# A change to a kernel

A Trainium2 kernel in Tile for eight cores. Each change is traced through the code before it is run; then its result is given, and at the end why.

## The inputs

From the reference program:

~~~python
kernel_name = 'mk_seq_postln_d1_jaxref_r4_3b8f8a'
~~~

The reference program's inputs, by name, type and shape, before any split over the cores:

~~~text
L0_attn_hidden_states: bfloat16 [8, 512, 512]
L0_attn_in_proj_w: bfloat16 [2048, 512]
L0_attn_conv_w: bfloat16 [1024, 4]
L0_attn_conv_b: bfloat16 [1024]
L0_attn_x_proj_w: bfloat16 [64, 1024]
L0_attn_dt_proj_w: bfloat16 [1024, 32]
L0_attn_dt_proj_b: bfloat16 [1024]
L0_attn_A_log: bfloat16 [1024, 16]
L0_attn_D: bfloat16 [1024]
L0_attn_out_proj_w: bfloat16 [512, 1024]
L0_ffn_gate_w: bfloat16 [8, 512]
L0_ffn_expert_w: bfloat16 [8, 512, 512]
L0_ffn_expert_b: bfloat16 [8, 512]
~~~

## The kernel

This version passes the check below.

~~~python
from concourse import mybir
import concourse.bass as bass
F32 = mybir.dt.float32
BF = mybir.dt.bfloat16
FH = mybir.dt.float16
AF = mybir.ActivationFunctionType
ALU = mybir.AluOpType
AX = ("core_a", "core_b", "hbm")
T = 128
NCH = 4
M = 8
NS = 16
NG = NCH * M * 4
NPE = 8
def input_shard_spec():
    return {
        "L0_attn_hidden_states": (AX, None, None),
        "L0_ffn_expert_w": (AX, None, None),
        "L0_attn_out_proj_w": (None, AX),
    }
def kernel(tc, ins, outs):
    nc = tc.nc
    PS = bass.MemoryType.PSUM
    g = {k.split("_", 2)[2] if k.startswith("L0_attn") or k.startswith("L0_ffn") else k: v for k, v in ins.items()}
    hid, w_in, conv_w, conv_b = g["hidden_states"], g["in_proj_w"], g["conv_w"], g["conv_b"]
    w_x, w_dt, b_dt, A_log, D_, w_o = g["x_proj_w"], g["dt_proj_w"], g["dt_proj_b"], g["A_log"], g["D"], g["out_proj_w"]
    gate_w, ew, eb = g["gate_w"], g["expert_w"], g["expert_b"]
    out = outs[0]
    groups = [list(range(8))]
    NPM = 4
    from contextlib import ExitStack
    with ExitStack() as st:
        pool = lambda name, bufs, **k: st.enter_context(tc.tile_pool(name=name, bufs=bufs, **k))
        cst = pool("cst", 1)
        stg = pool("stg", 2)
        wk = pool("wk", 2)
        wk1 = pool("wk1", 1)
        wk3 = pool("wk3", 3)
        dr = pool("dr", 2, space=bass.MemoryType.DRAM)
        pA = pool("pA", 1, space=PS)
        pB = pool("pB", 7 - 1 - NPM, space=PS)
        pY = pool("pY", 1, space=PS)
        pM = pool("pM", NPM, space=PS)
        st.enter_context(tc.manual_schedule(engines=None))
        x_sb = cst.tile([128, NCH, 512], BF, name="x_sb")
        ident = cst.tile([128, 128], BF, name="ident")
        identh = cst.tile([128, 128], FH, name="identh")
        ones = cst.tile([128, T], BF, name="ones")
        cw16 = cst.tile([128, M, 5], BF, name="cw16")
        cw = cst.tile([128, M, 5], F32, name="cw")
        smallw = wk3.tile([128, 2048], BF, name="h")
        xpn = smallw[:, 0:1024]
        dtn = smallw[:, 1024:2048].rearrange("p (m k) -> p m k", m=M)
        al = cst.tile([128, M, NS], BF, name="al")
        A32 = cst.tile([128, M, NS], F32, name="A32")
        D16 = cst.tile([128, M], BF, name="D16")
        gwn = wk3.tile([128, 512], BF, name="te")
        ebp = cst.tile([128, 512], BF, name="ebp")
        bias1 = cst.tile([128, 1], F32, name="bias1")
        g16 = cst.tile([128, 128], BF, name="g16")
        wT = cst.tile([128, 4, 2048], BF, name="wT")
        wall = cst.tile([128, 8, 5, 512], BF, name="wall")
        Dw = cst.tile([128, M, 5, 128], BF, name="Dw")
        DA = cst.tile([128, M, NPE, 128], BF, name="DA")
        DD = cst.tile([128, M, 128], BF, name="DD")
        xpT = cst.tile([128, M, 128], BF, name="xpT")
        dtT = cst.tile([128, 1024], BF, name="dtT")
        gwT = cst.tile([128, 4, 128], BF, name="gwT")
        xin = cst.tile([128, M, 3 + T], FH, name="xin")
        hl = cst.tile([128, M, NS], BF, name="hl")
        NDA = 8
        dAb = [cst.tile([128, 4, T], F32, name=f"dA{i}") for i in range(NDA)]
        wxs = stg.tile([128, 8, 512], BF, name="stg")
        wzs = stg.tile([128, 8, 512], BF, name="stg")
        nc.sync.dma_start(out=x_sb[:, 0, :], in_=hid[0, 0:128, :])
        def ld_wx(i):
            nc.sync.dma_start(out=wxs[:, 2 * i:2 * i + 2, :], in_=w_in[256 * i:256 * i + 256, :].rearrange("(m p) k -> p m k", p=128))
        ld_wx(0)
        nc.sync.dma_start(out=cw16[:, :, 0:4], in_=conv_w[:, :].rearrange("(m p) k -> p m k", p=128))
        nc.sync.dma_start(out=cw16[:, :, 4:5], in_=conv_b[:].rearrange("(m p o) -> p m o", p=128, o=1))
        ld_wx(1)
        ld_wx(2)
        nc.sync.dma_start(out=al[:], in_=A_log[:, :].rearrange("(m p) n -> p m n", p=128))
        ld_wx(3)
        nc.gpsimd.memset(ident[:], 1.0)
        nc.gpsimd.affine_select(out=ident[:], in_=ident[:], pattern=[[-1, 128]], compare_op=ALU.is_equal, fill=0.0, base=0, channel_multiplier=1)
        nc.gpsimd.memset(bias1[:], 1.0)
        nc.gpsimd.affine_select(out=bias1[:], in_=bias1[:], pattern=[[0, 1]], compare_op=ALU.is_equal, fill=0.0, base=-32, channel_multiplier=1)
        nc.vector.memset(smallw[:], 0.0)
        nc.vector.memset(ones[:], 1.0)
        nc.vector.memset(gwn[:], 0.0)
        nc.vector.memset(ebp[:], 0.0)
        nc.vector.memset(g16[:], 0.0)
        for i in range(NDA):
            nc.vector.memset(dAb[i][:, :, 0:1], 0.0)
        nc.sync.dma_start(out=xpn[0:32, :], in_=w_x[0:32, :])
        nc.sync.dma_start(out=xpn[64:80, :], in_=w_x[48:64, :])
        nc.sync.dma_start(out=xpn[96:112, :], in_=w_x[32:48, :])
        nc.sync.dma_start(out=dtn[:, :, 0:32], in_=w_dt[:, :].rearrange("(m p) k -> p m k", p=128))
        nc.sync.dma_start(out=dtn[:, :, 32:33], in_=b_dt[:].rearrange("(m p o) -> p m o", p=128, o=1))
        for i in range(2):
            nc.sync.dma_start(out=wzs[:, 4 * i:4 * i + 4, :], in_=w_in[1024 + 512 * i:1536 + 512 * i, :].rearrange("(m p) k -> p m k", p=128))
        nc.sync.dma_start(out=D16[:], in_=D_[:].rearrange("(m p) -> p m", p=128))
        nc.sync.dma_start(out=x_sb[:, 1:4, :], in_=hid[0, 128:512, :].rearrange("(c p) k -> p c k", p=128))
        nc.sync.dma_start(out=gwn[0:8, :], in_=gate_w[:, :])
        alt = [0]
        only = {"p": None}
        def pmt(dt=F32, shape=(4, 128)):
            if only["p"]:
                p, nm = only["p"]
                return p.tile([128, *shape], dt, name=nm)
            if wide[0]:
                alt[0] = (alt[0] + 1) % 7
                p, nm = [(pM, "pm"), (pB, "pb"), (pM, "pm"), (pA, "pa"), (pM, "pm"), (pB, "pb"), (pM, "pm")][alt[0]]
                return p.tile([128, *shape], dt, name=nm)
            return pM.tile([128, *shape], dt, name="pm")
        wide = [True]
        def acopy(d, s):
            nc.scalar.copy(d, s)
        def vcopy(d, s):
            nc.vector.tensor_copy(d, s)
        def transpose4(dst, srcs, ev, dt=BF):
            p = pmt(dt)
            for j, s in enumerate(srcs):
                nc.tensor.transpose(p[:, j, :], s, (ident if dt == BF else identh)[:])
            ev(dst, p[:])
        def load_exp_ln(sid=6):
            nc.scalar.add_instruction(mybir.InstLoadActFuncSet(name=nc.get_next_instruction_name(), act_func_set_id=sid, engine=mybir.EngineType.Activation))
        def prep_w(half, m, ev):
            src = wzs if half else wxs
            mm = half * 8 + m
            transpose4(wT[:, :, mm * 128:(mm + 1) * 128], [src[:, m, kt * 128:(kt + 1) * 128] for kt in range(4)], ev)
        def prep_Dw(hf):
            for m, k in [(m, k) for m in range(hf * 4, hf * 4 + 4) for k in range(4)] + [(m, 4) for m in range(hf * 4, hf * 4 + 4)]:
                if True:
                    nc.vector.tensor_scalar(out=Dw[:, m, k, :], in0=ident[:], scalar1=cw[:, m, k:k + 1], scalar2=None, op0=ALU.mult)
        def prep_Dw_p(sl):
            n = sl.stop - sl.start
            nc.gpsimd.tensor_tensor(out=Dw[:, sl], in0=ident[:].unsqueeze(1).unsqueeze(1).to_broadcast([128, n, 5, 128]),
                                    in1=cw16[:, sl].unsqueeze(3).to_broadcast([128, n, 5, 128]), op=ALU.mult)
        def prep_xpT(hf, ev):
            transpose4(xpT[:, hf * 4:hf * 4 + 4, :], [xpn[:, (hf * 4 + j) * 128:(hf * 4 + j + 1) * 128] for j in range(4)], ev)
        def prep_dtT(hf, ev):
            transpose4(dtT[:, hf * 512:(hf + 1) * 512].rearrange("p (j d) -> p j d", j=4), [dtn[:, hf * 4 + j, :] for j in range(4)], ev)
        def prep_DA_v(m):
            for i in range(NPE):
                n = i + 4 * (i // 4)
                nc.vector.tensor_scalar(out=DA[:, m, i, :], in0=ident[:], scalar1=A32[:, m, n:n + 1], scalar2=None, op0=ALU.mult)
        def prep_DA_p(m):
            for i in range(2):
                nc.gpsimd.tensor_tensor(out=DA[:, m, 4 * i:4 * i + 4, :], in0=ident[:].unsqueeze(1).to_broadcast([128, 4, 128]),
                                        in1=A32[:, m, 8 * i:8 * i + 4].unsqueeze(2).to_broadcast([128, 4, 128]), op=ALU.mult)
        def prep_DD():
            nc.gpsimd.tensor_tensor(out=DD[:], in0=ident[:].unsqueeze(1).to_broadcast([128, M, 128]),
                                    in1=D16[:].unsqueeze(2).to_broadcast([128, M, 128]), op=ALU.mult)
        own = {}
        def own_load():
            own["n"] = stg.tile([128, 8, 512], BF, name="stg")
            nc.sync.dma_start(out=own["n"][:, 0:4, :], in_=ew[0].rearrange("(a p) k -> p a k", p=128))
            nc.sync.dma_start(out=own["n"][:, 4, :].rearrange("p (a k) -> p a k", a=4), in_=w_o[:, :].rearrange("(a p) k -> p a k", p=128))
            nc.sync.dma_start(out=ebp[0:8, :], in_=eb[:, :])
            own["t"] = stg.tile([128, 8, 512], BF, name="stg")
        def own_T(i):
            n, t = own["n"], own["t"]
            if i < 4:
                srcs = [n[:, a, i * 128:(i + 1) * 128] for a in range(4)]
            else:
                srcs = [n[:, 4, a * 128:(a + 1) * 128] for a in range(4)]
            transpose4(t[:, i, :].rearrange("p (a o) -> p a o", a=4), srcs, vcopy)
        def own_send():
            with tc.collective(replica_groups=groups, shared_outs=[wall[:]], sems=1) as cc:
                (recv,) = cc.sems
                inc = cc.remote_dma_broadcast_einops(wall[:], own["t"][:, 0:5, :], remote_sem=recv, repeat="R p a f -> S p R a f")
                cc.wait_inc(recv, inc, acquire=[wall[:]])
        def prep_gate():
            transpose4(gwT[:], [gwn[:, kt * 128:(kt + 1) * 128] for kt in range(4)], vcopy)
        S = [dict() for _ in range(NCH)]
        def pro_xT(c, ev=acopy):
            s = S[c]
            s["xT"] = wk.tile([128, 4, T], BF, name="xT")
            transpose4(s["xT"][:], [x_sb[:, c, kt * 128:(kt + 1) * 128] for kt in range(4)], ev)
            s["xin"] = xin
            if c == 0:
                nc.gpsimd.memset(xin[:, :, 0:3], 0.0)
            else:
                nc.gpsimd.tensor_copy(xin[:, :, 0:3], xin[:, :, T:T + 3])
        def mm_w(c, p, j, m):
            for kt in range(4):
                nc.tensor.matmul(p[:, j, :], wT[:, kt, m * 128:(m + 1) * 128], S[c]["xT"][:, kt, :], start=(kt == 0), stop=(kt == 3))
        def pro_in(c, i, ev=acopy):
            s = S[c]
            hf, j = i // 4, i % 4
            if j == 0:
                s["pin"] = pmt()
            mm_w(c, s["pin"], j, i)
            if j == 3:
                ev(s["xin"][:, hf * 4:hf * 4 + 4, 3:3 + T], s["pin"][:])
        def pro_conv(c, m):
            s = S[c]
            hf, j = m // 4, m % 4
            if j == 0:
                s["pc", hf] = pmt()
            p = s["pc", hf]
            for k in range(4):
                nc.tensor.matmul(p[:, j, :], Dw[:, m, k, :], s["xin"][:, m, k:k + T], start=(k == 0), stop=False)
            nc.tensor.matmul(p[:, j, :], Dw[:, m, 4, :], ones[:], start=False, stop=True)
        def pro_z(c, i):
            s = S[c]
            hf, j = i // 4, i % 4
            if j == 0:
                s["pz", hf] = pmt()
            mm_w(c, s["pz", hf], j, 8 + i)
            if i == 0:
                s["sz"] = wk.tile([128, M, T], FH, name="sz")
            if j == 3:
                acopy(s["sz"][:, hf * 4:hf * 4 + 4, :], s["pz", hf][:])
        def silu_x(c, hf):
            s = S[c]
            if hf == 0:
                s["xc"] = wk.tile([128, M, T], FH, name="xc")
            nc.scalar.activation(s["xc"][:, hf * 4:hf * 4 + 4, :], s["pc", hf][:], AF.Silu)
        def silu_z(c):
            sz = S[c]["sz"]
            nc.scalar.activation(sz[:], sz[:], AF.Silu)
        def pro_silu(c):
            silu_x(c, 0)
            silu_x(c, 1)
            silu_z(c)
            if c == 1:
                silu_z(0)
                S[0]["zdone"] = G
            load_exp_ln()
        def pro_xp(c):
            s = S[c]
            xc = s["xc"]
            p = pmt(F32, (512,))
            s["pxp"] = p
            for m in range(M):
                nc.tensor.matmul(p[:, 0:T], xpT[:, m, :], xc[:, m, :], start=(m == 0), stop=(m == M - 1))
        def pro_xp2(c):
            s = S[c]
            xc, p = s["xc"], s["pxp"]
            for m in range(M):
                nc.tensor.matmul(p[:, T:T + NS], xc[:, m, :], xpT[:, m, 96:112], start=(m == 0), stop=(m == M - 1))
            s["dtC"] = wk.tile([128, T], BF, name="dtC")
            s["BT"] = wk.tile([128, NS], F32, name="BT")
            if c == 0:
                nc.vector.tensor_scalar(out=s["dtC"][:], in0=p[:, 0:T], scalar1=bias1[:], scalar2=None, op0=ALU.add)
                nc.vector.tensor_copy(s["BT"][:], p[:, T:T + NS])
            else:
                nc.scalar.activation(s["dtC"][:], p[:, 0:T], AF.Identity, bias=bias1[:])
                nc.scalar.copy(s["BT"][:], p[:, T:T + NS])
            cd = dr.tile([NS, T], BF, name="cd")
            nc.sync.dma_start(out=cd[:], in_=s["dtC"][64:80, :])
            s["Cb"] = wk.tile([128, NS, T], BF, name="Cb")
            nc.sync.dma_start(out=s["Cb"][:], in_=cd[:].partition_broadcast(128))
        def pro_Bd(c, q):
            s = S[c]
            if q == 0:
                s["Bd"] = wk.tile([128, NS, T], BF, name="Bd")
            s["nBd"] = q + 1
            if c == 0:
                for n in range(4 * q, 4 * q + 4):
                    nc.vector.tensor_scalar(out=s["Bd"][:, n, :], in0=ident[:], scalar1=s["BT"][:, n:n + 1], scalar2=None, op0=ALU.mult)
            else:
                nc.gpsimd.tensor_tensor(out=s["Bd"][:, 4 * q:4 * q + 4, :], in0=ident[:].unsqueeze(1).to_broadcast([128, 4, 128]),
                                        in1=s["BT"][:, 4 * q:4 * q + 4].unsqueeze(2).to_broadcast([128, 4, 128]), op=ALU.mult)
        def pro_dt(c, hf):
            s = S[c]
            if hf == 0:
                s["dl"] = wk.tile([128, M, T], BF, name="dl")
            p = pmt()
            for j in range(4):
                m = hf * 4 + j
                nc.tensor.matmul(p[:, j, :], dtT[:, m * 128:(m + 1) * 128], s["dtC"][:], start=True, stop=True)
            a = wk.tile([128, 4, T], F32, name="spa")
            nc.scalar.activation(a[:], p[:], AF.Abs)
            nc.scalar.activation(a[:], a[:], AF.Exp, scale=-1.0)
            nc.scalar.activation(a[:], a[:], AF.Ln, bias=1.0)
            s["spp", hf] = (p, a)
        def pro_sp(c, hf):
            s = S[c]
            p, a = s["spp", hf]
            sl = slice(hf * 4, hf * 4 + 4)
            nc.vector.scalar_tensor_tensor(out=s["dl"][:, sl, :], in0=p[:], scalar=0.0, in1=a[:], op0=ALU.max, op1=ALU.add)
            u = wk.tile([128, 4, T], BF, name="u")
            nc.vector.tensor_tensor(out=u[:], in0=s["dl"][:, sl, :], in1=s["xc"][:, sl, :], op=ALU.mult)
            s["u", hf] = u
            if hf == 1:
                s["uready"] = True
        def pro_u(c, hf):
            s = S[c]
            if hf == 0:
                s["uT"] = wk.tile([128, 1024], BF, name="uT")
            transpose4(s["uT"][:, hf * 512:(hf + 1) * 512].rearrange("p (j d) -> p j d", j=4), [s["u", hf][:, j, :] for j in range(4)], acopy)
        def pro_da0(c):
            s = S[c]
            e = wk1.tile([128, M, NS], F32, name="e0")
            nc.gpsimd.tensor_tensor(out=e[:], in0=A32[:], in1=s["dl"][:, :, 0:1].to_broadcast([128, M, NS]), op=ALU.mult)
            s["e0"] = e
        def pro_da0b(c):
            s = S[c]
            e = s["e0"]
            s["da0"] = wk1.tile([128, M, NS], F32, name="da0")
            nc.scalar.activation(s["da0"][:], e[:], AF.Exp)
        gt = {}
        def on_pe(G):
            return G % 4 == 0 or (G % 4 == 2 and G < 3 * 32)
        def g_pa(G):
            c, m, q = G // 32, (G // 4) % 8, G % 4
            s = S[c]
            pa = pA.tile([128, 4, T], F32, name="pa")
            for j in range(4):
                nc.tensor.matmul(pa[:, j, :], DA[:, m, 2 * q + j, :], s["dl"][:, m, :], start=True, stop=True)
            s["pa", m, q] = pa
        def g_exp(G):
            c, m, q = G // 32, (G // 4) % 8, G % 4
            dA = dAb[G % NDA]
            if on_pe(G):
                nc.scalar.activation(dA[:, :, 1:], S[c]["pa", m, q][:, :, 1:], AF.Exp)
            else:
                for j in range(4):
                    n = 4 * q + j
                    nc.scalar.activation(dA[:, j, 1:], S[c]["dl"][:, m, 1:], AF.Exp, scale=A32[:, m, n:n + 1])
        def g_pb(G):
            c, m, q = G // 32, (G // 4) % 8, G % 4
            s = S[c]
            pb = pB.tile([128, 4, T], F32, name="pb")
            nc.tensor.matmul(pb[:].rearrange("p a t -> p (a t)"), s["uT"][:, m * 128:(m + 1) * 128],
                             s["Bd"][:, 4 * q:4 * q + 4, :].rearrange("p a t -> p (a t)"), start=True, stop=(c == 0))
            if c > 0:
                nc.tensor.matmul(pb[:, :, 0], ident[:], gt[c, m][:, 4 * q:4 * q + 4], start=False, stop=True)
            s["pb", m, q] = pb
        def g_gt(c, m):
            if 0 < c < NCH:
                gt[c, m] = wk3.tile([128, NS], BF, name="gt")
                nc.gpsimd.tensor_tensor(out=gt[c, m][:], in0=S[c]["da0"][:, m, :], in1=hl[:, m, :], op=ALU.mult)
        def g_scan(G):
            c, m, q = G // 32, (G // 4) % 8, G % 4
            s = S[c]
            if q == 0:
                s["h", m] = wk3.tile([128, NS, T], BF, name="h")
            nc.vector.tensor_tensor_scan(s["h", m][:, 4 * q:4 * q + 4, :].rearrange("p a t -> p (a t)"),
                                         dAb[G % NDA][:].rearrange("p a t -> p (a t)"), s["pb", m, q][:].rearrange("p a t -> p (a t)"),
                                         0.0, ALU.mult, ALU.add)
        def g_prod(G):
            c, m, q = G // 32, (G // 4) % 8, G % 4
            s = S[c]
            h = s["h", m]
            if G >= NG - 2:
                if G == NG - 2:
                    s["pr", m, 3] = wk3.tile([128, 8, T], BF, name="pr")
                eng, sl = (nc.gpsimd, slice(0, 4)) if G == NG - 2 else (nc.vector, slice(4, 8))
                eng.tensor_tensor(out=s["pr", m, 3][:, sl, :], in0=h[:, 4 * q:4 * q + 4, :], in1=s["Cb"][:, 4 * q:4 * q + 4, :], op=ALU.mult)
                return
            pr = wk3.tile([128, 8, T], BF, name="pr")
            k = 4 * (q - 1)
            nc.gpsimd.tensor_tensor(out=pr[:], in0=h[:, k:k + 8, :], in1=s["Cb"][:, k:k + 8, :], op=ALU.mult)
            s["pr", m, q] = pr
            if q == 3 and c + 1 < NCH:
                nc.gpsimd.tensor_copy(hl[:, m, :], h[:, :, T - 1])
        def g_py(G, half):
            c, m, q = G // 32, (G // 4) % 8, G % 4
            s = S[c]
            py = py4[:, m % 4, :]
            if q == 1 and half == 0:
                nc.tensor.matmul(py, DD[:, m, :], s["xc"][:, m, :], start=True, stop=False)
            for j in range(4 * half, 4 * half + 4):
                nc.tensor.matmul(py, ident[:], s["pr", m, q][:, j, :], start=False, stop=(q == 3 and j == 7))
        def g_gate(c, m):
            s = S[c]
            if m == 0:
                s["yg"] = wk.tile([128, M, T], BF, name="yg")
            nc.vector.tensor_tensor(out=s["yg"][:, m, :], in0=py4[:, m % 4, :], in1=s["sz"][:, m, :], op=ALU.mult)
        def ln_stats(src, eps=1e-5):
            st6 = wk1.tile([128, 6], F32, name="st6")
            mv = wk1.tile([128, 2], F32, name="mv")
            rs = wk.tile([128, 2], F32, name="rs")
            ve = wk.tile([128, 2], F32, name="ve")
            nc.vector.bn_stats(st6[:], src)
            nc.vector.bn_aggr(mv[:], st6[:])
            nc.vector.tensor_scalar(out=ve[:, 0:1], in0=mv[:, 1:2], scalar1=eps, scalar2=None, op0=ALU.add)
            nc.vector.tensor_scalar(out=ve[:, 1:2], in0=mv[:, 0:1], scalar1=-1.0, scalar2=None, op0=ALU.mult)
            return rs, ve
        def ln_apply(dst, src, rsve):
            rs, ve = rsve
            nc.scalar.activation(rs[:, 0:1], ve[:, 0:1], AF.Ln)
            nc.scalar.activation(rs[:, 0:1], rs[:, 0:1], AF.Exp, scale=-0.5)
            nc.scalar.activation(rs[:, 1:2], ve[:, 1:2], AF.Copy, scale=rs[:, 0:1])
            nc.scalar.activation(dst, src, AF.Identity, bias=rs[:, 1:2], scale=rs[:, 0:1])
        def epi_out(c, i):
            s = S[c]
            if i == 0:
                s["po"] = pmt(F32, (512,)) if c < NCH - 1 else pA.tile([128, 512], F32, name="pa")
                nc.tensor.matmul(s["po"][:], ident[:], x_sb[:, c, :], start=True, stop=False)
            for m in ((0, 1), (2, 3, 4), (5, 6, 7), (5,), (6,), (7,))[i]:
                nc.tensor.matmul(s["po"][:], s["yg"][:, m, :], wall[:, m, 4, :], start=False, stop=(m == M - 1))
        def epi_ln1(c):
            s = S[c]
            s["rs1"] = ln_stats(s["po"][:])
        def epi_ln1b(c):
            s = S[c]
            s["x1"] = wk.tile([128, 512], FH, name="x1")
            ln_apply(s["x1"][:], s["po"][:], s["rs1"])
        def epi_x1T(c):
            s = S[c]
            s["x1T"] = wk.tile([128, 4, T], FH, name="x1T")
            transpose4(s["x1T"][:], [s["x1"][:, kt * 128:(kt + 1) * 128] for kt in range(4)], acopy, FH)
        def epi_gate1(c):
            s = S[c]
            p = pmt(F32, (512,))
            for kt in range(4):
                nc.tensor.matmul(p[:, 0:8], s["x1T"][:, kt, :], gwT[:, kt, 0:8], start=(kt == 0), stop=(kt == 3))
            s["plg"] = p
        def epi_gate1b(c):
            s = S[c]
            p = s["plg"]
            lg = wk1.tile([128, 8], F32, name="lg")
            nc.vector.tensor_copy(lg[:], p[:, 0:8])
            t8 = wk1.tile([128, 8], F32, name="t8")
            nc.vector.max(t8[:], lg[:])
            nm = wk1.tile([128, 1], F32, name="nm")
            nc.vector.tensor_scalar(out=nm[:], in0=t8[:, 0:1], scalar1=-1.0, scalar2=None, op0=ALU.mult)
            e8 = wk1.tile([128, 8], F32, name="e8")
            s["gate"] = (lg, t8, e8, nm)
        def epi_gate1c(c):
            lg, t8, e8, nm = S[c]["gate"]
            nc.scalar.activation(e8[:], lg[:], AF.Exp, bias=nm[:])
        def epi_gate2(c):
            s = S[c]
            lg, t8, e8, nm = s["gate"]
            ge = wk.tile([128, 8], F32, name="ge")
            sm = wk1.tile([128, 1], F32, name="sm")
            nc.vector.scalar_tensor_tensor(out=ge[:], in0=lg[:], scalar=t8[:, 1:2], in1=e8[:], op0=ALU.is_ge, op1=ALU.mult, accum_out=sm[:])
            nc.vector.reciprocal(sm[:], sm[:])
            nc.vector.tensor_scalar(out=ge[:], in0=ge[:], scalar1=sm[:], scalar2=None, op0=ALU.mult)
            s["ge"] = ge
            nc.vector.tensor_copy(g16[:, 0:8], ge[:])
        def epi_gate3(c):
            s = S[c]
            pt = pmt(BF)
            nc.tensor.transpose(pt[:, 0, :], g16[:], ident[:])
            s["gT"] = wk1.tile([128, 128], BF, name="gT")
            nc.scalar.copy(s["gT"][:], pt[:, 0, :])
        def epi_moe_mm(c, e, half=None):
            s = S[c]
            if half != 1:
                s["pe", e] = pmt(F32, (512,))
            for kt in (range(4) if half is None else range(2 * half, 2 * half + 2)):
                nc.tensor.matmul(s["pe", e][:], s["x1T"][:, kt, :], wall[:, e, kt, :], start=(kt == 0), stop=(kt == 3))
        def epi_moe_ev(c, e):
            s = S[c]
            if e in DVE_E[c]:
                if e == DVE_E[c][0]:
                    s["acc"] = wk1.tile([128, 512], FH, name="acc")
                nc.vector.scalar_tensor_tensor(out=s["acc"][:], in0=s["pe", e][:], scalar=s["ge"][:, e:e + 1],
                                               in1=(s["x1"] if e == DVE_E[c][0] else s["acc"])[:], op0=ALU.mult, op1=ALU.add)
            else:
                te = wk3.tile([128, 512], BF, name="te")
                nc.scalar.activation(te[:], s["pe", e][:], AF.Copy, scale=s["ge"][:, e:e + 1])
                s["te", e] = te
        def epi_moe_pf(c, alone=False):
            s = S[c]
            s["pf"] = pmt(F32, (512,))
            nc.tensor.matmul(s["pf"][:], s["gT"][:], ebp[:], start=True, stop=alone)
        def epi_moe_acc(c, e):
            s = S[c]
            if e == 7:
                nc.tensor.matmul(s["pf"][:], identh[:], s["acc"][:], start=False, stop=True)
            elif e not in DVE_E[c]:
                nc.tensor.matmul(s["pf"][:], ident[:], s["te", e][:], start=False, stop=False)
        def epi_fin(c):
            s = S[c]
            s["rs2"] = ln_stats(s["pf"][:])
        def epi_finb(c):
            s = S[c]
            rs = s["rs2"]
            s["res"] = wk1.tile([128, 512], BF, name="res")
            ln_apply(s["res"][:], s["pf"][:], rs)
        def epi_send(c):
            s = S[c]
            ev = stg.tile([128, 8, 512], BF, name="stg")
            with tc.collective(replica_groups=groups, shared_outs=[ev[:]], sems=1) as cc:
                (recv,) = cc.sems
                inc = cc.remote_dma_broadcast_einops(ev[:], s["res"][:], remote_sem=recv, repeat="R p f -> S p R f")
                cc.wait_inc(recv, inc, acquire=[ev[:]])
            s["ev"] = ev
        def epi_store(c):
            nc.sync.dma_start(out=out[:, c * 128:(c + 1) * 128, :].rearrange("r p f -> p r f"), in_=S[c]["ev"][:])
        def U(cost, gap, f, *a, act=0.0, ps=0, need=0, tag=None, after=()):
            def run():
                f(*a)
            run.nm = getattr(f, '__name__', '') + str(a)
            run.head = run.early = False
            ch = a[0] if a else 0
            run.act, run.ps, run.need, run.tag, run.after = act, ps, max(need, ps), tag and (ch, tag), [((ch, t), lag) for t, lag in after]
            return (cost, gap, run)
        def four(i, act=0.43):
            return dict(ps={0: 1, 3: -1}.get(i % 4, 0), act=act if i % 4 == 3 else 0.0)
        def pro_phase1(c):
            L = [U(264, 0, pro_xT, c, act=0.43, need=1)]
            L += [U(264, 2 if i == 0 else 0, pro_in, c, i, **four(i)) for i in range(8)]
            L += [U(330, 0, pro_conv, c, i, ps=int(i % 4 == 0)) for i in range(4)]
            L += [U(264, 0, pro_z, c, i, **four(i)) for i in range(8)]
            L += [U(330, 0, pro_conv, c, i, ps=int(i % 4 == 0)) for i in range(4, 8)]
            return L
        def pro_phase2(c):
            A = [U(528, 1, pro_xp, c, ps=1), U(528, 0, pro_xp2, c, act=0.3, ps=-1), U(264, 2, pro_dt, c, 0, act=1.4, ps=1), U(264, 0, pro_dt, c, 1, act=1.4, ps=1),
                 U(0, 3, pro_sp, c, 0, ps=-1), U(0, 0, pro_sp, c, 1, ps=-1), U(0, 0, pro_da0, c), U(0, 3, pro_da0b, c, act=0.2)]
            B = [U(264, 1, pro_u, c, 0, act=0.43, need=1), U(264, 0, pro_u, c, 1, act=0.43, need=1)]
            return A, B
        def weave(A, B):
            out_ = []
            na, nb = len(A), len(B)
            ib = 0
            for ia, a in enumerate(A):
                out_.append(a)
                while ib * na < (ia + 1) * nb and ib < nb:
                    out_.append(B[ib])
                    ib += 1
            return out_ + B[ib:]
        def epi_units(c):
            def ev(e):
                return U(0, 0, epi_moe_ev, c, e, act=0.0 if e in DVE_E[c] else 0.52, ps=-1, tag=f"ev{e}", after=((f"mm{e}", 1), ("g2", 1)))
            def mm(e):
                return [U(530, 0, epi_moe_mm, c, e, 0, ps=1, after=(("xt", 0),)), U(530, 0, epi_moe_mm, c, e, 1, tag=f"mm{e}")]
            L = [U(800, 0, epi_out, c, 0, ps=1), U(800, 0, epi_out, c, 1), U(800, 0, epi_out, c, 2, tag="o"),
                 U(0, 0, epi_ln1, c, tag="ls", after=(("o", 1),)), U(0, 0, epi_ln1b, c, act=0.95, ps=-1, tag="ln", after=(("ls", 1),)),
                 U(264, 0, epi_x1T, c, act=0.43, need=1, tag="xt", after=(("ln", 0),)),
                 U(100, 0, epi_gate1, c, ps=1, tag="g1", after=(("xt", 0),)), U(0, 0, epi_gate1b, c, ps=-1, tag="g1b", after=(("g1", 1),)),
                 U(0, 0, epi_gate1c, c, act=0.2, tag="g1c", after=(("g1b", 1),)), U(0, 0, epi_gate2, c, tag="g2", after=(("g1c", 0.5),)),
                 *mm(0), *mm(1),
                 U(60, 0, epi_gate3, c, act=0.15, need=1, tag="g3", after=(("g2", 1),)), U(264, 0, epi_moe_pf, c, ps=1, after=(("g3", 0.2),))]
            for e in range(8):
                L.append(ev(e))
                if e + 2 < 8:
                    L += mm(e + 2)
                if e > 0 and (e - 1) not in DVE_E[c]:
                    L.append(U(264, 0, epi_moe_acc, c, e - 1, after=((f"ev{e-1}", 0),)))
            L += [U(264, 0, epi_moe_acc, c, 7, tag="acc", after=(("ev7", 1),)), U(0, 0, epi_fin, c, tag="fs", after=(("acc", 1),)), U(0, 0, epi_finb, c, act=0.95, ps=-1, tag="fin", after=(("fs", 1),)),
                  U(0, 0, epi_send, c, tag="send", after=(("fin", 1),)), U(0, 0, epi_store, c, after=(("send", 4),))]
            for i in range(10):
                L[i][2].head = i < 7
                L[i][2].early = True
            return L
        def pro_list(c):
            L = []
            P1 = pro_phase1(c + 1) if c + 1 < NCH else []
            if c == 0:
                pw = [U(264, 0, prep_w, 1, m, vcopy, need=1) for m in range(8)]
                L += [U(264, 0, pro_dt, 0, 1, act=1.4, ps=1), ] + pw[0:3] + [U(0, 1, pro_sp, 0, 1, ps=-1), U(264, 1, pro_u, 0, 1, act=0.43, need=1)]
                L += pw[3:] + [U(0, 0, own_load)]
                L += [U(264, 1 if i == 0 else 0, pro_z, 0, i, **four(i)) for i in range(8)]
            if c + 1 == NCH:
                return L
            A, B = pro_phase2(c + 1)
            if c > 0:
                P1 = P1[:13] + [U(0, "s8", lambda: None)] + P1[13:]
            L += P1 + [U(0, "hole5" if c == 0 else "hole4", pro_silu, c + 1, ps=-2)]
            if c == 0:
                L += [U(264, 0, own_T, i, need=1) for i in range(5)] + [U(264, 0, prep_gate, need=1), U(0, 0, own_send)]
            L += A + B
            return L
        DVE_E = {0: (1, 4, 7), 1: (1, 7), 2: (1, 7), 3: (1, 3, 4, 5, 6)}
        ASC = 0.78
        DBG = True
        load_exp_ln()
        warm = pY.tile([128, 4, T], F32, name="py4")
        def warm_up(n):
            for i in range(n):
                nc.tensor.matmul(warm[:, i % 4, :], ident[:], ident[:], start=True, stop=True)
        def Dw_v(m, ks):
            for k in ks:
                nc.vector.tensor_scalar(out=Dw[:, m, k, :], in0=ident[:], scalar1=cw[:, m, k:k + 1], scalar2=None, op0=ALU.mult)
        warm_up(14)
        pro_xT(0, vcopy)
        warm_up(4)
        nc.vector.tensor_copy(cw[:, 0:4, :], cw16[:, 0:4, :])
        prep_w(0, 0, acopy)
        prep_w(0, 1, vcopy)
        Dw_v(0, range(5))
        for sl in (slice(3, 4), slice(4, 6), slice(6, 8)):
            prep_Dw_p(sl)
        pro_in(0, 0)
        pro_in(0, 1)
        prep_w(0, 2, acopy)
        prep_w(0, 3, vcopy)
        Dw_v(1, range(3))
        prep_w(0, 4, acopy)
        prep_w(0, 5, vcopy)
        Dw_v(1, range(3, 5))
        Dw_v(2, range(2))
        pro_in(0, 2)
        pro_in(0, 3)
        nc.scalar.activation(A32[:], al[:], AF.Exp)
        load_exp_ln(18)
        prep_w(0, 6, vcopy)
        prep_w(0, 7, vcopy)
        Dw_v(2, range(2, 5))
        pro_in(0, 4)
        pro_in(0, 5)
        for m in range(2):
            pro_conv(0, m)
        pro_in(0, 6)
        pro_in(0, 7, vcopy)
        nc.vector.tensor_scalar(out=A32[:], in0=A32[:], scalar1=-1.0, scalar2=None, op0=ALU.mult)
        for m in range(2, 4):
            prep_DA_p(m)
        prep_DD()
        for m in range(2, 4):
            pro_conv(0, m)
        silu_x(0, 0)
        prep_xpT(0, vcopy)
        prep_xpT(1, vcopy)
        for i in range(4, 8):
            pro_conv(0, i)
        silu_x(0, 1)
        load_exp_ln()
        prep_dtT(0, vcopy)
        prep_dtT(1, vcopy)
        pro_xp(0)
        pro_xp2(0)
        pro_dt(0, 0)
        pro_Bd(0, 0)
        prep_DA_v(0)
        pro_sp(0, 0)
        g_pa(0)
        pro_u(0, 0)
        pro_Bd(0, 1)
        prep_DA_v(1)
        for m in range(4, 8):
            prep_DA_p(m)
        nc.gpsimd.tensor_copy(identh[:], ident[:])
        wide[0] = False
        py4 = pY.tile([128, 4, T], F32, name="py4")
        LE = NDA - 2
        CMAX = 1000.0
        BUD = [1000.0, 750.0, 750.0, 800.0]
        npa = 0
        exp_done = {-1: 0.0, -2: 0.0}
        act_free = 0.0
        for n in range(2):
            g_exp(n)
            exp_done[n] = 0.0
            npa += 1
        g_pb(0)
        PYL = 4
        GDL = 2
        pq, eqs, gates = [], [], []
        psum = [0]
        rel = []
        res = {}
        stt = {"p": [9, 0.0], "e": [9, 0.0]}
        done = {"p": 0.0, "e": 0.0}
        def ready(q, key, k, force):
            cost, gap, f = q[0]
            if psum[0] + f.need + sum(t > G for t in rel) > NPM:
                return False
            if gap == "s8":
                return k >= 6
            if isinstance(gap, str):
                return force or npa - G >= 5
            if force:
                return True
            if any(G < res.get(t, 1e9) + lag for t, lag in f.after):
                return False
            if stt[key][0] < min(gap, 3) or (gap and G < stt[key][1] - 0.3):
                return False
            return f.act < 0.9 or npa - G >= 4
        def emit(q, key, k):
            nonlocal act_free
            cost, gap, f = q.pop(0)
            f()
            hole = int(gap[4:]) if isinstance(gap, str) and gap[0] == "h" else 0
            if DBG:
                print('DBG', key, G // 32, k, npa - G, round(act_free - G, 2), f.nm, psum[0], round(credit, 0))
            act_free = max(act_free, G) + ASC * (hole + f.act)
            psum[0] += f.ps
            rel[:] = [t for t in rel if t > G]
            if f.act or hole:
                for _ in range(max(-f.ps, 1 if f.need > f.ps == 0 else 0)):
                    rel.append(act_free)
            done[key] += cost
            if f.nm.startswith("pro_xp2"):
                bdq.extend((min(act_free + 0.5 + 2 * i, G - k + 22 + 2 * i), G // 32 + 1, i) for i in range(4))
            if f.tag:
                res[f.tag] = act_free if f.act else G
            stt[key][0] = 0
            if hole or f.act:
                stt[key][1] = act_free
            elif gap:
                stt[key][1] = 0.0
            return cost
        credit = 0.0
        last_pe = 0
        bdq = [(0, 0, 2), (0, 0, 3)]
        sq = []
        for G in range(NG):
            k = G % 32
            c = G // 32
            if k == 0 and G < NG:
                assert not pq, len(pq)
                pq = pro_list(c)
                stt["p"] = [9, 0.0]
                done["p"] = 0.0
            if k == 6 and 0 < c < NCH:
                eqs.append(epi_units(c - 1))
            P = G - PYL - 2 - GDL
            if P >= 0 and P % 4 == 3:
                gates.append((P // 32, (P // 4) % 8))
            while gates and (gates[0][0] > 0 or G >= S[0].get("zdone", 99) + 3):
                g_gate(*gates.pop(0))
            if bdq and G % 2 == 0 and G >= bdq[0][0]:
                _, bc, bi = bdq.pop(0)
                pro_Bd(bc, bi)
            if G + 1 < NG:
                while bdq and (G + 1) // 32 == bdq[0][1] and bdq[0][2] <= (G + 1) % 4:
                    _, bc, bi = bdq.pop(0)
                    pro_Bd(bc, bi)
                g_pb(G + 1)
            emitted = 0
            while npa < NG and npa <= G + LE and emitted < 2 and (npa < 32 or "uready" in S[npa // 32]):
                if on_pe(npa):
                    if exp_done.get(last_pe, 0.0) > G - 0.3 and npa > G + 2:
                        break
                    g_pa(npa)
                    last_pe = npa
                g_exp(npa)
                act_free = max(act_free, G) + ASC * (0.45 if on_pe(npa) else 1.1)
                exp_done[npa] = act_free
                npa += 1
                emitted += 1
            if G < NG:
                g_scan(G)
                if G % 4 == 3 and G + 5 < NG and G >= 27:
                    g_gt((G + 5) // 32, ((G + 5) // 4) % 8)
                if G % 2 == 1 or G == NG - 2:
                    g_prod(G)
            for half in range(2):
                P = G - PYL - half
                if P >= 0 and P % 2 == 1 and P < NG:
                    g_py(P, half)
            for key in stt:
                stt[key][0] += 1
            if G in (NG - 6, NG - 3):
                epi_out(c, int(G == NG - 3))
            credit = min(credit + BUD[c] + (100.0 if k < 16 and 0 < c < 3 else 0.0), CMAX)
            force = k >= 26
            for q in eqs:
                while q and q[0][2].nm.startswith(("epi_send", "epi_store")):
                    sq.append(q.pop(0))
            eqs = [q for q in eqs if q]
            if sq and ready(sq, "e", k, False):
                emit(sq, "e", k)
            while pq or eqs:
                order = [q for q in eqs if q and q[0][2].head] + [pq] + [q for q in eqs if q and not q[0][2].head]
                pick = None
                for q in order:
                    key = "p" if q is pq else "e"
                    if not q:
                        continue
                    if key == "e":
                        if q is not eqs[0] and (not q[0][2].early or (q[0][2].need and psum[0] + q[0][2].need + sum(t > G for t in rel) >= NPM)):
                            continue
                        if q[0][2].need and not ready(q, key, k, False):
                            for i in range(1, min(4, len(q))):
                                if q[i][2].nm.startswith("epi_moe_ev") and ready(q[i:], key, k, False):
                                    q.insert(0, q.pop(i))
                                    break
                    fo = force and key == "p"
                    if ready(q, key, k, fo) and (fo or q[0][0] == 0 or credit >= q[0][0] / 2):
                        pick = q
                        break
                if pick is None:
                    break
                credit -= emit(pick, "p" if pick is pq else "e", k)
                if pick is not pq and not pick:
                    eqs = [q for q in eqs if q]
            if k == 31:
                print("DBG", c, [len(q) for q in eqs], credit)
        c = NCH - 1
        s = S[c]
        rest = sq + [u for q in eqs for u in q]
        while any(u[2].nm.startswith(("epi_moe_pf", "epi_gate", "epi_x1T", "epi_ln1")) for u in rest):
            rest.pop(0)[2]()
        def run(kind, n=99, e=None):
            i = 0
            while i < len(rest) and n > 0:
                if rest[i][2].nm.startswith(kind):
                    rest.pop(i)[2]()
                    n -= 1
                else:
                    i += 1
        def run_acc():
            left = {u[2].nm[-2] for u in rest if u[2].nm.startswith("epi_moe_ev")}
            while rest and any(u[2].nm.startswith("epi_moe_acc") for u in rest) and next(u[2].nm[-2] for u in rest if u[2].nm.startswith("epi_moe_acc")) not in left:
                run("epi_moe_acc", 1)
        g_py(NG - 5, 1)
        g_py(NG - 3, 0)
        g_py(NG - 3, 1)
        epi_out(c, 3)
        g_py(NG - 1, 0)
        g_py(NG - 1, 1)
        g_gate(c, 6)
        epi_out(c, 4)
        g_gate(c, 7)
        while any(u[2].nm.startswith("epi_moe_mm") for u in rest):
            run("epi_moe_ev", 1)
            run("epi_moe_mm", 2)
            run_acc()
        run("epi_moe_ev", 2)
        epi_out(c, 5)
        run_acc()
        run("epi_moe_ev")
        run_acc()
        epi_ln1(c)
        epi_ln1b(c)
        pw = pB.tile([128, 512], F32, name="pb")
        for i in range(4):
            nc.tensor.matmul(pw[:], ident[:], x_sb[:, c, :], start=True, stop=True)
        run("epi_fin", 1)
        only["p"] = pA, "pa"
        epi_x1T(c)
        epi_gate1(c)
        only["p"] = pB, "pb"
        epi_moe_mm(c, 0)
        epi_gate1b(c)
        epi_gate1c(c)
        epi_moe_mm(c, 1)
        epi_gate2(c)
        only["p"] = pM, "pm"
        epi_moe_mm(c, 2)
        x7 = wk3.tile([128, 512], BF, name="te")
        nc.vector.tensor_scalar(out=x7[:], in0=s["x1"][:], scalar1=s["ge"][:, 7:8], scalar2=None, op0=ALU.mult)
        epi_moe_ev(c, 0)
        epi_moe_ev(c, 1)
        run("epi_finb")
        run("epi_send")
        epi_moe_mm(c, 3)
        only["p"] = pA, "pa"
        epi_gate3(c)
        only["p"] = pM, "pm"
        epi_moe_pf(c)
        epi_moe_ev(c, 2)
        epi_moe_mm(c, 4)
        x7T = wk3.tile([128, 8, T], BF, name="pr")
        only["p"] = pA, "pa"
        transpose4(x7T[:, 0:4, :], [x7[:, kt * 128:(kt + 1) * 128] for kt in range(4)], acopy)
        only["p"] = pB, "pb"
        epi_moe_acc(c, 0)
        epi_moe_ev(c, 3)
        epi_moe_mm(c, 5)
        epi_moe_ev(c, 4)
        epi_moe_acc(c, 2)
        epi_moe_mm(c, 6)
        epi_moe_ev(c, 5)
        epi_moe_ev(c, 6)
        for kt in range(4):
            nc.tensor.matmul(s["pf"][:], x7T[:, kt, :], wall[:, 7, kt, :], start=False, stop=False)
        nc.tensor.matmul(s["pf"][:], identh[:], s["acc"][:], start=False, stop=True)
        only["p"] = None
        run("epi_store")
        epi_fin(c)
        epi_finb(c)
        epi_send(c)
        epi_store(c)
        assert not rest, [u[2].nm for u in rest]
~~~

## The check

Each version is built for the chip and then run in the instruction-level simulator with its race detector on. The run must end, and the outputs must be finite and agree with the reference within bounds. A version can fail by a data race, a semaphore race, a deadlock, NaN or inf, wrong values, a read of memory that it has not written, or a refusal by the build. The simulator fills memory that was never written with NaN and refuses most reads of bytes that still belong to an earlier tile. Tile gives a tile its slot at its first write; tiles of one tag take their slots in the order in which the code first writes them, while other ready work may be reordered; a deadlock over slots is found when the kernel is built.

## Change 1, to the kernel above

~~~diff
--- before.py
+++ after.py
@@ -369,6 +369,7 @@
                 nc.tensor.matmul(py, ident[:], s["pr", m, q][:, j, :], start=False, stop=(q == 3 and j == 7))
         def g_gate(c, m):
             s = S[c]
+            s[f"g{m}"] = True
             if m == 0:
                 s["yg"] = wk.tile([128, M, T], BF, name="yg")
             nc.vector.tensor_tensor(out=s["yg"][:, m, :], in0=py4[:, m % 4, :], in1=s["sz"][:, m, :], op=ALU.mult)
@@ -492,7 +493,7 @@
                 f(*a)
             run.nm = getattr(f, '__name__', '') + str(a)
             run.head = run.early = False
-            ch = a[0] if a else 0
+            run.ch = ch = a[0] if a else 0
             run.act, run.ps, run.need, run.tag, run.after = act, ps, max(need, ps), tag and (ch, tag), [((ch, t), lag) for t, lag in after]
             return (cost, gap, run)
         def four(i, act=0.43):
@@ -645,7 +646,7 @@
             npa += 1
         g_pb(0)
         PYL = 4
-        GDL = 2
+        GDL = 3
         pq, eqs, gates = [], [], []
         psum = [0]
         rel = []
@@ -657,7 +658,11 @@
             if psum[0] + f.need + sum(t > G for t in rel) > NPM:
                 return False
             if gap == "s8":
-                return k >= 6
+                return k >= GDL + 4
+            if f.nm.startswith("epi_out") and f.nm.endswith("2)") and G < 32 * (f.ch + 1) + 5 + GDL:
+                return False
+            if f.nm.startswith("pro_z") and f.nm.endswith("3)") and G < 32 * (f.ch - 1) + 5 + GDL:
+                return False
             if isinstance(gap, str):
                 return force or npa - G >= 5
             if force:
@@ -795,6 +800,8 @@
             left = {u[2].nm[-2] for u in rest if u[2].nm.startswith("epi_moe_ev")}
             while rest and any(u[2].nm.startswith("epi_moe_acc") for u in rest) and next(u[2].nm[-2] for u in rest if u[2].nm.startswith("epi_moe_acc")) not in left:
                 run("epi_moe_acc", 1)
+        if "g5" not in s:
+            g_gate(c, 5)
         g_py(NG - 5, 1)
         g_py(NG - 3, 0)
         g_py(NG - 3, 1)
~~~

### Trace

1. Hunks in order.
- `g_gate` sets a Python key `s[f"g{m}"]`. No instruction is added.
- `U` stores `run.ch`, the first argument of the unit.
- `GDL` goes from 2 to 3. This shifts when gates are appended, so DVE reads of `py4` (tag py4, one bank) and `sz`, and writes of `yg`, come one group later.
- `ready`: `s8` opens at `k >= GDL + 4` = 7. Units `epi_out(c, 2)` and `pro_z(c, 3)` get a lower bound on G.
- Tail: `g_gate(c, 5)` is issued if "g5" is absent from S[3].

2. Names. The keys "g0".."g7" go into S[c]. Other string keys there are "gate", "ge", "gT", "xT" and so on, and none is "g1" or "g2"; those occur only as tags in `res`, a different dict. `run.ch` is set on every unit, including the lambda (0) and `own_load` (0). `f.nm` for epi_out is `epi_out(0, 2)`, which ends with "2)"; `pro_z(2, 3)` ends with "3)". `prep_w(1, 3)` and `own_T(3,)` do not start with pro_z. Names are good.

3. Gate times. `P = G - PYL - 2 - GDL` is G - 9, appended when P % 4 == 3, so gate (c, m) lands at G = 32c + 4m + 12; before it was +11. First: gate (0,0) due at 12. Middle: gate (1,3) at 56. Gate (c,7) lands at 32(c+1) + 8. Last in the loop: for c=3, 108 + 4m ≤ 127 gives m ≤ 4, at 124.

4. Is column m%4 of `py4` overwritten before its gate? The group of m is emitted by `g_py` at local G = 4m+5, 4m+6, 4m+7 and 4m+8. Its successor in the same column, m+4, starts at 4m+21. The gate at 4m+12 lies between. The DD matmul's start=True for m+1 at 4m+9 clears bits over the whole bank; the PSUM page of the Trainium skill says bits, not data, are cleared, so column m keeps its finished value. Groups m and m+1 do not interleave, so no partial sum loses its bits. The gate now sits between q=3's two halves for m+1; both engines touch one bank there, and the automatic dependency on the shared tile orders them.

5. Chunk 0 waits for `zdone`: gates hold until `G >= zdone + 3`. Gate (0,0) must be emitted by the head of G=21. Does the new `pro_z` guard delay `pro_silu(1)`? Costs ahead of `pro_z(1, 3)`: pro_dt 264, eight prep_w 2112, pro_u 264, eight pro_z 2112, then pro_xT 264, pro_in 2112, four pro_conv 1320, three pro_z 792, total 9240. Credit is at most 1000 per group, with an overspend of at most half a unit, so through G=7 about 8130 is spent. The unit cannot come before G=9, and the guard asks G ≥ 8. It does not bind, so emission in chunk 0 is as before and zdone is unchanged.

6. `sz`, two slots. `sz(c)` is first written by the acopy at `pro_z(c, 3)` and takes the slot of `sz(c-2)`, last read by gate (c-2,7) at G = 32(c-1)+8. The guard blocks the unit while G < 32(c-1)+8. At equality the gate was emitted at the head of the same iteration, before any `emit`. The guard stands before `if force`, so forcing does not pass it. With c=2: gate (0,7) at 40, unit at 40 or later. ACT therefore waits on a DVE instruction already ahead in program order, which itself needs silu_z(0) and g_py already emitted. No cycle.

7. `yg` readers. `epi_out(c, 2)` reads m=5,6,7; the guard gives G ≥ 32(c+1)+8, where gate 7 is already emitted. `epi_out(c, 1)` needs gate 4, at 32c+28, and the units arrive at 32(c+1)+6. `yg(c)` is first written at 32c+12 and needs `yg(c-2)` released by `epi_out(c-2, 2)`, a head unit emitted around k=8 of the previous window. That closes.

8. Does the guard on epi_out stall the schedule? Credit is capped at 1000 and each part costs 800. At k=6 part 0 leaves 200 at most; part 1 needs 400, so it goes at k=7 or later, and part 2 at k=8 or later. The guard never binds.

9. `s8` at 7 rather than 6. The 13 units before it cost 3696, so it is reached around k=5. Before, one pro_z could take the remaining 200 at k=6; now it goes at k=7, where credit after part 1 is again about 200. The loss to the cap is about 50. The window holds about 25000 of credit, against roughly 9200 for pq and 13000 for the epilogue, and `force` acts from k=26, so `assert not pq` should hold. PSUM accounting through `psum` and `rel` is untouched; the z tile is allocated one group later under the same test against NPM.

10. Window 3. `pro_list(3)` is empty. Direct calls: `epi_out(3, 0)` at 122 reads m=0,1 (gates at 108, 112). `epi_out(3, 1)` at 125 reads m=2,3,4; gate 4 is at 124, emitted earlier. That is the tightest read and it holds.

11. Tail. Gate (3,5) would be due at 128, never reached, so "g5" is absent and `g_gate(c, 5)` runs first. Its group ended at 96+28=124, and column 1 has no later writer. `epi_out(c, 3)` reads yg m=5 only after that. Gates 6 and 7 were explicit already, after their g_py calls. Each gate of chunk 3 thus runs once.

12. Could DVE and PE block each other with the later gate? Gate at G=40 waits for g_py emitted at 39, which needs the product of group 35, on GpSimd, and scan 35, already earlier on DVE. PE's part 2 at 40 waits for that gate. `g_pb(41)` needs scan 39, before the gate on DVE. Acyclic.

13. Weighing: the delay by one group is matched at each consumer. The riskiest access is the read of yg m=5 by `epi_out(c, 3)`, closed by `if "g5" not in s`; next is the sz slot, closed by the pro_z guard. A small residual risk lies in the shifted order of units in windows 1 and 2. The forecast is a pass.

Verdict before the run: it passes the check (chance of passing: 88 in 100).

### Result

The version passed the check.

## Why change 1 passed

A near version read memory that it had not written, or went out of bounds:

~~~text
concourse.bass_interp.WorkerFailure: Worker process crashed during simulation: 1 (exit code 1), 2 (exit code 1), 3 (exit code 1), 4 (exit code 1), 5 (exit code 1), 6 (exit code 1), 7 (exit code 1), 8 (exit code 1)
Worker 1 raised RuntimeError: Attempt to read data for sbuf tensor yg_3145 (id: 255) accessed memory that's potentially conflicting with
- yg_1625 (line 373, id: 116)
(The other workers' errors are in this exception's `raised`, and on stderr.)
~~~

From that version to this one:

~~~diff
--- before.py
+++ after.py
@@ -370,4 +370,5 @@
         def g_gate(c, m):
             s = S[c]
+            s[f"g{m}"] = True
             if m == 0:
                 s["yg"] = wk.tile([128, M, T], BF, name="yg")
@@ -800,4 +801,6 @@
             while rest and any(u[2].nm.startswith("epi_moe_acc") for u in rest) and next(u[2].nm[-2] for u in rest if u[2].nm.startswith("epi_moe_acc")) not in left:
                 run("epi_moe_acc", 1)
+        if "g5" not in s:
+            g_gate(c, 5)
         g_py(NG - 5, 1)
         g_py(NG - 3, 0)
~~~

The place most likely to break is `yg` column 5 of chunk 3. With `GDL = 3`, `P = G - PYL - 2 - GDL` is G - 9, so gate (3, m) falls due at 108 + 4m. The loop ends at G = 127, so gate 4 runs at 124 and gate 5 would fall due at 128. With `GDL = 2` it fell due at 127, inside the loop.

In the tail, `epi_out(c, 3)` multiplies `s["yg"][:, 5, :]`. The lines `if "g5" not in s:` and `g_gate(c, 5)` write that column first; `s[f"g{m}"] = True` tells them whether the loop already did.

The near version lacks exactly these lines. Its run stopped on a read of `yg_3145` conflicting with `yg_1625`. `wk` has two slots, so the `yg` of chunk 3 takes the slot of chunk 1's. The message names neither chunk nor column, but the only instruction that the repair adds writes column 5 of chunk 3's `yg`, and with it the read passes. The deciding rule, from the message and the stated check, is that the simulator refuses most reads of bytes still belonging to an earlier tile. What the near version would do on a chip was not run.

The trace in hindsight. The forecast was right. Step 11 decided it: gate 5 of chunk 3 is due at 128, never reached by the loop, and the tail call runs before `epi_out(c, 3)`. Step 3's count (m ≤ 4, at 124) recounts correctly.

Step 10 is false in "That is the tightest read": that read stands one group after its gate, while the tail calls `epi_out(c, 4)` directly after `g_gate(c, 6)`, whose column it reads. The conclusion is unaffected.

The pass settles for the simulator the doubt left in step 13 about shifted unit order in windows 1 and 2, and the estimate in step 9 that `assert not pq` holds.

To carry over. When a delay constant in a software-pipelined loop grows, recount which delayed step now falls past the last trip, and check that the tail issues it before its first reader.
